# A change to a kernel

A Trainium2 kernel in raw Bass. Each change is traced through the code before it is run; then its result is given, and at the end why.

## The inputs

From the reference program:

~~~python
kernel_name = 'mk_adaln_attn_ffn_d1_seqx_r4_40bc87'
~~~

The reference program's inputs, by name, type and shape:

~~~text
x: float32 [64, 64, 1024]
cond_128: float32 [64, 128]
fside_S_0: float32 [64]
L0_cond_W0: float32 [128, 128]
L0_cond_b0: float32 [128]
L0_cond_W1: float32 [128, 128]
L0_cond_b1: float32 [128]
L0_cond_W2: float32 [128, 8]
L0_cond_b2: float32 [8]
L0_cond_weight: float32 [8, 64, 64, 1]
L0_cond_bias_k: float32 [8, 64]
L0_attn_Wq: float32 [1024, 32, 32]
L0_attn_bq: float32 [32, 32]
L0_attn_Wk: float32 [1024, 32, 1]
L0_attn_bk: float32 [32, 1]
L0_attn_Wv: float32 [1024, 32, 1]
L0_attn_bv: float32 [32, 1]
L0_cond2_weight: float32 [64, 16, 9]
L0_cond2_c_weight: float32 [64, 128]
L0_ffn_packed_weight: uint8 [512, 1024]
L0_ffn_scale: float32 []
L0_ffn_zero_point: float32 []
L0_ffn_bias: float32 [1024]
~~~

## The kernel

This version passes the check below. Parts that the changes do not touch are left out, as marked.

~~~python
import concourse.bass as bass
from concourse import mybir
from contextlib import ExitStack
F32 = mybir.dt.float32
F32R = mybir.dt.float32r
I32 = mybir.dt.int32
U8 = mybir.dt.uint8
U16 = mybir.dt.uint16
ALU = mybir.AluOpType
ACT = mybir.ActivationFunctionType
AX = mybir.AxisListType
P = 128
B, S, D = 64, 64, 1024
DH, NH = 32, 32
KE = 8
R = D // P
G, CG = 4, 16
TAPS, PAD = 9, 4
UB = 4
TU = 2
UT = UB * S
TN = UB // TU
NU = B // UB
NT = NU * TU
SLOTS = 16
SLICES = P // KE
W3 = 3 * DH
MW = P + 1
HALF = D // 2
ZLIM = 1000.0
NXT = 2
NXN = 3
NZ = 7
NP = NU + 1
AT = {}
NCOLS = 0
# ... lines 37 to 39 left out
def block_program(nc, xt_in, xc_in, cols, mix_w, wq, wvk, conv_w, ctx_w, packed_t, xn_in, bias_in, out):
    ctx = ExitStack()
    with ctx:
        def sb(name, shape, dt=F32):
            return ctx.enter_context(nc.sbuf_tensor(name, shape, dt))
        def ps(name):
            return ctx.enter_context(nc.psum_tensor(name, [P, 512], F32))
        def sem(name):
            return ctx.enter_context(nc.semaphore(name))
        xt = sb("xt", [P, NXT, R, UT])
        xn = sb("xn", [P, NXN, TU, D])
        bias_n = sb("bias_n", [P, D])
        xc = sb("xc", [P, 2, UB, G, MW])
        o_c = sb("o_c", [P, 2, UB, G, DH])
        c_hi = sb("c_hi", [P, UB, G, MW], F32R)
# ... lines 55 to 109 left out
        def qkv(a):
            return p_sm[a % 2][:, 0:TU * W3].rearrange("p (t w) -> p t w", t=TU)
        def z_ps(a):
            if a in (2, 3):
                return p_f[1][:, 0:TU * W3]
            if a in (5, 6):
                return p_sm[1][:, TU * W3:2 * TU * W3]
            return p_sm[(a + (a >= NZ)) % 2][:, TU * W3:2 * TU * W3]
        def z_sb(a):
            return z_own[:, a % NZ, :, :] if a % NZ < 3 else z_late[:, a % NZ - 3, :, :]
        def top(a):
            return p_sm[a % 2][:, TU * W3:TU * W3 + TU * DH].rearrange("p (t d) -> p t d", t=TU)
        def num(a):
            return p_sm[a % 2][:, TU * W3 + TU * DH:TU * W3 + 2 * TU * DH].rearrange("p (t d) -> p t d", t=TU)
        def o_val(k):
            if k < TU:
                return o_first[:, k, 1:P + 1].rearrange("p (d j) -> p d j", j=4)[:, :, 0]
            return o_sb[:, (k // TU) % 2, k % TU, :]
        def copies(p, g):
            return ((p_f[0], p_ut[0], p_ut[1], p_f[0]), (p_f[0], p_sm[0]) * 2)[p][g][:, 0:TN * MW].rearrange("p (n m) -> p n m", n=TN)
        def col3(a):
            return p_sm[a % 2][:, 4 * W3:5 * W3]
        o_dram = nc.dram_tensor("o_dram", [NU, UT, DH], F32).ap()
# ... lines 133 to 140 left out
        s_x = [sem(f"s_xt{i}") for i in range(NXT)]
        s_xn = [sem(f"s_xn{i}") for i in range(NXN)]
        s_bias = sem("s_bias")
        s_xc = [sem(f"s_xcl{i}") for i in range(2)]
        s_out = [sem(f"s_out{i}") for i in range(NXN)]
        s_ow = sem("s_ow")
        s_oc = [sem(f"s_oc{i}") for i in range(2)]
# ... lines 148 to 178 left out
        s_top = sem("s_top")
        s_score = sem("s_score")
        s_sub = sem("s_sub")
        s_exp = sem("s_exp")
        s_den = sem("s_den")
        s_pv = sem("s_pv")
        s_num = sem("s_num")
        s_rden = sem("s_rden")
        s_o = sem("s_o")
        s_xo = sem("s_xo")
        s_xb = sem("s_xb")
        s_add = sem("s_add")
        s_ch = sem("s_ch")
        s_cl = sem("s_cl")
        s_conv = sem("s_conv")
        s_u = sem("s_u")
        s_ut = sem("s_ut")
        s_uh = sem("s_uh")
        s_ul = sem("s_ul")
        s_f = sem("s_f")
        s_res = sem("s_res")
        block = ctx.enter_context(nc.Block())
        def unit_of(p):
            return max(p - 1, 0)
        def batches(p):
            return range(TN * p, TN * p + TN) if p < TU else range(UB)
        def added(p, g):
            return G * p + g + 1 if p < TU else TU * G + 3 * (G * (p - TU) + g + 1)
        def rows_of(v, p, g):
            n = batches(p)
            return v[:, n[0]:n[-1] + 1, g, :]
        def columns(v, p):
            return v[:, 0:len(batches(p)) * P]
        def ut_view(v, p, g):
            n = batches(p)
            return v[:, unit_of(p) % 2, :, n[0] * S:n[-1] * S + S].rearrange("p r (n g c) -> p g n r c", n=len(n), g=G)[:, g, :, :, :]
        def weights(nibble, half):
            return w_ffn[:, :, 512 * half:512 * half + 512].rearrange("p r (q e) -> p r q e", e=2)[:, :, :, nibble]
        Z_SLOT = (1, 6)
        CONV_SLOT = (3, 5, 8, 10)
        UT_SLOT = (7, 9, 11, 12)
        MIX_SLOT = 13
        @block.sync
        def _(eng):
            def load_x(u):
                if u >= NXT:
                    eng.wait_ge(s_z, u - NXT + 1)
                eng.dma_start(xt[:, u % NXT, :, :], xt_in[u]).then_inc(s_x[u % NXT], 16)
            def load_n(u):
                if u >= NXN:
                    eng.wait_ge(s_out[u % NXN], 32 * (u // NXN))
                eng.dma_start(xn[:, u % NXN, :, :], xn_in[u].rearrange("t p l -> p t l")).then_inc(s_xn[u % NXN], 16)
            def load_c(u):
                if u >= 2:
                    eng.wait_ge(s_cl, G * u)
                eng.dma_start(xc[:, u % 2, :, :, :], xc_in[u]).then_inc(s_xc[u % 2], 16)
            def store(k):
                u, t = k // TU, k % TU
                eng.wait_ge(s_res, 2 * k + 2)
                eng.dma_start(out[u, t], xn[:, u % NXN, t, :]).then_inc(s_out[u % NXN], 16)
            def save_o(a, t):
                eng.wait_ge(s_o, TU * a + t + 1)
                eng.dma_start(o_dram[a, t * P:(t + 1) * P, :], o_sb[:, a % 2, t, :]).then_inc(s_ow, 16)
            def spread_o(a):
                eng.wait_ge(s_ow, 32 * a)
                eng.wait_ge(s_add, added(max(a - 1, 1), G - 1))
                for r in range(R):
                    eng.dma_start(o_c[r * CG:(r + 1) * CG, a % 2, :, :, :].rearrange("c n g d -> c (n g) d"),
                                  o_dram[a].rearrange("(k c) d -> c k d", c=CG)).then_inc(s_oc[a % 2], 16)
            def load_wq(n, r, c, at):
                eng.dma_start(wq_home[c][:, at:at + len(r) * D], wq[:, r[0]:r[-1] + 1, :]).then_inc(s_wq[n], 16)
            eng.dma_start(cols_sb[:, :], cols).then_inc(s_small, 16)
            eng.dma_start(w3[:, :, DH:W3], wvk).then_inc(s_wvk, 16)
            load_wq(0, (0, 1), 0, 0)
            load_wq(1, (2, 3), 1, 0)
            load_x(0)
            load_wq(2, (4, 5), 2, 0)
            load_wq(3, (6,), 3, 0)
            load_wq(4, (7,), 3, D)
            eng.dma_start(packed[:, :, :], packed_t).then_inc(s_pk, 16)
            eng.wait_ge(s_w3, 2)
            load_x(1)
            eng.dma_start(cw[:, :, :, :], conv_w).then_inc(s_cw, 16)
            eng.dma_start(ctx_sb[:, :, :], ctx_w).then_inc(s_ctx, 16)
            load_x(2)
            load_c(0)
            load_x(3)
            eng.wait_ge(s_w3, 4)
            load_n(0)
            eng.dma_start(bias_n[:, :], bias_in).then_inc(s_bias, 16)
            load_x(4)
            load_c(1)
            load_x(5)
            for i in range(1, NU + 2):
                d = i - 2
                if 0 <= d - 1 < NU:
                    store(TU * (d - 1) + 1)
                if 2 <= i and i + 5 < NU:
                    load_x(i + 5)
                if i < NU:
                    save_o(i, 0)
                    if 2 <= i < NU - 1:
                        load_c(i + 1)
                    save_o(i, 1)
                    if i == 1:
                        load_x(6)
                    spread_o(i)
                    if i == 1:
                        load_c(2)
                    if i < NXN:
                        eng.wait_ge(s_w3, 2 * i + 4)
                    load_n(i)
                if 0 <= d < NU:
                    store(TU * d)
            store(NT - 1)
            for n in range(NXN):
                eng.wait_ge(s_out[n], 32 * len(range(n, NU, NXN)))
        @block.gpsimd
        def _(eng):
            eng.memset(ident[:, :], 0.0).then_inc(s_ident, 1)
            eng.wait_ge(s_ident, 1)
# ... lines 300 to 304 left out
            eng.wait_ge(s_wq[2], 16)
            eng.tensor_tensor(heads[:, :, 0:NH // 2], heads[:, :, 0:NH // 2], heads[:, :, NH // 2:NH], ALU.add).then_inc(s_half, 1)
            eng.wait_ge(s_nib, 1)
            eng.wait_ge(s_zp, 5)
            eng.tensor_scalar(weights(0, 1), low4[:, :, 256:512], zp[:, 4:5], None, ALU.add).then_inc(s_wfp, 1)
            eng.wait_ge(s_cw, 16)
            eng.tensor_copy(cw_hi[:, :, :, :], cw[:, :, :, :]).then_inc(s_cwh, 1)
            eng.wait_ge(s_cwh, 1)
            eng.tensor_tensor(cw_lo[:, :, :, :], cw[:, :, :, :], cw_hi[:, :, :, :].bitcast(F32), ALU.subtract).then_inc(s_cwl, 1)
            def add_o(p, g):
                b = unit_of(p)
                x4 = xc[:, b % 2, :, g, 1:MW].rearrange("p n (d j) -> p n d j", j=4)
                x0 = xc[:, b % 2, :, g, 0:P].rearrange("p n (d j) -> p n d j", j=4)
                o = o_c[:, b % 2, :, g, :]
                if g == 0:
                    eng.wait_ge(s_xc[b % 2], 16 * (b // 2 + 1))
                    eng.wait_ge(s_oc[b % 2], 16 * R * ((b + 1) // 2))
                else:
                    eng.wait_ge(s_add, added(p, g - 1))
                eng.tensor_tensor(x4[:, :, :, 0:3], x4[:, :, :, 0:3], o.unsqueeze(3).broadcast_to([P, UB, DH, 3]), ALU.add).then_inc(s_add, 1)
                eng.tensor_tensor(x4[0:64, :, :, 3], x4[0:64, :, :, 3], o[0:64], ALU.add).then_inc(s_add, 1)
                eng.wait_ge(s_add, added(p, g) - 2)
                eng.tensor_tensor(x0[64:P, :, :, 0], x0[64:P, :, :, 0], o[64:P], ALU.add).then_inc(s_add, 1)
            def c_low(p, g):
                if p >= TU:
                    eng.wait_ge(s_add, added(p, min(g + 1, G - 1)))
                eng.wait_ge(s_ch, G * p + g + 1)
                if p >= TU:
                    eng.wait_ge(s_conv, G * (p - 1) + g + 1)
                eng.tensor_tensor(rows_of(c_lo, p, g), rows_of(xc[:, unit_of(p) % 2, :, :, :], p, g),
                                  rows_of(c_hi, p, g).bitcast(F32), ALU.subtract).then_inc(s_cl, 1)
            def x_bias(k):
                u = k // TU
                if k % TU == 0 and u:
                    eng.wait_ge(s_add, added(u + 1, G - 1))
                eng.wait_ge(s_xn[u % NXN], 16 * (u // NXN + 1))
                if k == 0:
                    eng.wait_ge(s_bias, 16)
                x = xn[:, u % NXN, k % TU, :]
                eng.tensor_tensor(x, x, bias_n[:, :], ALU.add).then_inc(s_xb, 1)
            def x_o(k):
                u, t = k // TU, k % TU
                eng.wait_ge(s_xb, k + 1)
                eng.wait_ge(s_o, k + 1)
                runs = xn[:, u % NXN, t, :].rearrange("p (d e) -> p d e", d=DH)
                eng.tensor_tensor(runs, runs, o_val(k).unsqueeze(2).broadcast_to([P, DH, D // DH]), ALU.add).then_inc(s_xo, 1)
            for p in range(NP):
                if p < TU:
                    for g in range(G):
                        c_low(p, g)
                    x_bias(p)
                    x_o(p)
                else:
                    add_o(p, 0)
                    add_o(p, 1)
                    if p > TU:
                        c_low(p, 0)
                    add_o(p, 2)
                    if p > TU:
                        c_low(p, 1)
                    add_o(p, 3)
                    if p > TU:
                        c_low(p, 2)
                        c_low(p, 3)
                    for t in range(TU):
                        x_bias(TU * unit_of(p) + t)
                        x_o(TU * unit_of(p) + t)
        @block.scalar
        def _(eng):
            eng.dma_start(mixw, mix_w).then_inc(s_mw, 16)
            for n, bias in enumerate((b0_sb, b1_sb)):
                eng.wait_ge(s_pe0, n + 1)
                eng.activation(h_sb[:, n, :], p_sm[0][:, 64 * n:64 * n + 64], ACT.Gelu, bias=bias).then_inc(s_act0, 1)
            eng.wait_ge(s_att, 2)
            eng.activation(att[:, 1, :], att[:, 0, :], ACT.Exp, scale=-1.0, bias=att_s[:, 0:1], accum_out=att_s[:, 1:2]).then_inc(s_act0, 1)
            for j in range(4):
                eng.wait_ge(s_mixed, j + 1)
                eng.activation(mix_t[:, :, CG * j:CG * j + CG].rearrange("p t s -> p s t"),
                               p_mixed[j][:, :].rearrange("p (s t) -> p s t", t=NT), ACT.Copy).then_inc(s_mixt, 1)
            def convert_weights(half, part):
                eng.wait_ge(s_nib, half + 1)
                eng.wait_ge(s_zp, 5)
                eng.activation(weights(half, part), (low4, packed)[half][:, :, 256 * part:256 * part + 256], ACT.Identity, bias=zp[:, 4:5]).then_inc(s_wf, 1)
            def z_copy(a):
                eng.wait_ge(s_z, a + 1)
                if a >= NZ:
                    eng.wait_ge(s_mix, a - NZ + 1)
                if a == 0:
                    for t in range(TU):
                        ins = eng.activation(z_sb(0)[:, t, :], p_conv[t][:, 0:W3], ACT.Copy)
                    ins.then_inc(s_zc, 1)
                else:
                    eng.activation(z_sb(a).rearrange("p t w -> p (t w)"), z_ps(a), ACT.Copy).then_inc(s_zc, 1)
            def exp(a, t):
                eng.wait_ge(s_sub, TU * a + t + 1)
                flat = prob[:, t, :, :].rearrange("p d e -> p (d e)")
                eng.activation(flat, flat, ACT.Exp, scale=float(DH) ** -0.5).then_inc(s_exp, 1)
            def c_high(p, g):
                eng.wait_ge(s_add, added(p, g))
                if p >= TU:
                    eng.wait_ge(s_conv, G * (p - 1) + g + 1)
                eng.activation(rows_of(c_hi, p, g), rows_of(xc[:, unit_of(p) % 2, :, :, :], p, g), ACT.Copy).then_inc(s_ch, 1)
            def u_copy(p, g):
                eng.wait_ge(s_conv, G * p + g + 1)
                if G * p + g >= 2:
                    eng.wait_ge(s_ut, G * p + g - 1)
                for i, n in enumerate(batches(p)):
                    bat = UB * unit_of(p) + n
                    ins = eng.activation(u_sb[:, g % 2, i * P:(i + 1) * P], p_conv[g % 2][:, i * P:(i + 1) * P], ACT.Identity,
                                         bias=u_bias[:, g, bat:bat + 1], scale=sc)
                ins.then_inc(s_u, 1)
            def u_high(p, g):
                eng.wait_ge(s_ut, G * p + g + 1)
                b = unit_of(p)
                if b >= 2:
                    eng.wait_ge(s_f, 4 * (b - 1))
                eng.activation(ut_view(u_hi, p, g), columns(p_ut[g % 2], p).rearrange("p (n r c) -> p n r c", n=len(batches(p)), r=R), ACT.Copy).then_inc(s_uh, 1)
            eng.wait_ge(s_ident, 2)
            eng.activation(sel[:, :, :, :], ident[:, :].rearrange("p (q c) -> p q c", c=CG).unsqueeze(2).broadcast_to([P, TN * G, R, CG]), ACT.Copy).then_inc(s_sel, 1)
            z_copy(0)
            convert_weights(0, 0)
            z_copy(1)
            exp(0, 0)
            eng.wait_ge(s_cb, 1)
            eng.wait_ge(s_cbs, 1)
            for g in range(G):
                eng.activation(u_bias[:, g, :], p_ut[0][:, B * g:B * g + B], ACT.Identity, bias=cbs[:, g:g + 1], scale=sc).then_inc(s_ub, 1)
            convert_weights(1, 0)
            exp(0, 1)
            z_copy(2)
            eng.wait_ge(s_ub, G)
            c_high(0, 0)
            c_high(0, 1)
            c_high(0, 2)
            c_high(0, 3)
            u_copy(0, 0)
            u_copy(0, 1)
# ... lines 442 to 447 left out
            convert_weights(1, 1)
            c_high(1, 0)
            c_high(1, 1)
            exp(1, 0)
            c_high(1, 2)
            c_high(1, 3)
            z_copy(3)
            u_copy(1, 0)
            u_copy(1, 1)
            u_high(1, 0)
            u_copy(1, 2)
            exp(1, 1)
            u_high(1, 1)
            u_copy(1, 3)
            u_high(1, 2)
            u_high(1, 3)
            z_copy(4)
            exp(2, 0)
            exp(2, 1)
            z_copy(5)
            for p in range(TU, NP):
                b = unit_of(p)
                a = b + 1
                c_high(p, 0)
                c_high(p, 1)
                if b > 1 and a < NU:
                    exp(a, 0)
                c_high(p, 2)
                u_copy(p, 0)
                if b > 1 and a < NU:
                    exp(a, 1)
                c_high(p, 3)
                u_copy(p, 1)
                if 1 < b < NU - 5:
                    z_copy(b + 5)
                u_high(p, 0)
                u_copy(p, 2)
                u_high(p, 1)
                if b == 1:
                    z_copy(6)
                u_copy(p, 3)
                u_high(p, 2)
                u_high(p, 3)
        @block.vector
        def _(eng):
            eng.wait_ge(s_small, 16)
            eng.wait_ge(s_pe0, 3)
            eng.scalar_tensor_tensor(out=att[:, 0, :], in0=p_sm[0][0:B, 128:128 + KE], scalar=-1.0, in1=b2_sb, op0=ALU.mult, op1=ALU.subtract).then_inc(s_att, 1)
            eng.wait_ge(s_att, 1)
            eng.tensor_reduce(att_s[:, 0:1], att[:, 0, :], AX.X, ALU.min).then_inc(s_att, 1)
            eng.wait_ge(s_act0, 3)
            eng.reciprocal(att_s[:, 2:3], att_s[:, 1:2]).then_inc(s_att, 1)
            eng.wait_ge(s_att, 3)
            eng.tensor_scalar(att_r[:, :, :], att[:, 1, :].unsqueeze(1).broadcast_to([B, SLICES, KE]), att_s[:, 2:3], None, ALU.mult).then_inc(s_att, 1)
            eng.wait_ge(s_pe0, 4)
            eng.tensor_tensor(att_t[:, :, :], p_sm[0][:, 192:192 + B].unsqueeze(1).broadcast_to([P, 4, B]),
                              own.unsqueeze(2).broadcast_to([P, 4, B]), ALU.mult).then_inc(s_att, 1)
            def sum_heads(n, r, c, at, count=NH):
                eng.wait_ge(s_wq[n], 16)
                eng.tensor_reduce(w3[:, r[0]:r[-1] + 1, 0:DH],
                                  wq_home[c][:, at:at + len(r) * D].rearrange("p (t d h) -> p t d h", t=len(r), h=NH)[:, :, :, 0:count],
                                  AX.X, ALU.add).then_inc(s_w3, len(r))
            sum_heads(0, (0, 1), 0, 0)
            eng.wait_ge(s_pe0, 5)
# ... lines 512 to 522 left out
            eng.wait_ge(s_zp, 3)
            eng.tensor_tensor(zp[:, 3:4], zp[:, 2:3], zero, ALU.subtract).then_inc(s_zp, 1)
            eng.tensor_scalar(zp[:, 4:5], zp[:, 2:3], -1.0, None, ALU.mult).then_inc(s_zp, 1)
            eng.wait_ge(s_zp, 4)
# ... lines 527 to 529 left out
            eng.wait_ge(s_rest, 1)
            eng.tensor_tensor(rest_lo[:, :], rest, rest_hi[:, :].bitcast(F32), ALU.subtract).then_inc(s_rest, 1)
            sum_heads(2, (4,), 2, 0)
            eng.wait_ge(s_half, 1)
# ... lines 534 to 536 left out
            def down(v):
                return v.unsqueeze(2).broadcast_to([P, DH, DH])
            def along(v):
                return v.unsqueeze(1).broadcast_to([P, DH, DH])
            def bias_of_qkv(a):
                if a == 0:
                    eng.wait_ge(s_col, 1)
                for t in range(TU):
                    eng.scalar_tensor_tensor(out=qkv_bias[:, t, :], in0=col3(a if a else 1), scalar=mix_bias[:, TU * a + t:TU * a + t + 1],
                                             in1=bias3[:, :], op0=ALU.mult, op1=ALU.add).then_inc(s_qb, 1)
                if a == 0:
                    eng.tensor_copy(col3(0), col3(1)).then_inc(s_colc, 1)
            def softmax_top(a):
                eng.wait_ge(s_mix, a + 1)
                if a:
                    bias_of_qkv(a)
                eng.wait_ge(s_qb, TU * (a + 1))
                eng.tensor_tensor(k_sb[:, :, :], qkv(a)[:, :, 2 * DH:W3], qkv_bias[:, :, 2 * DH:W3], ALU.add).then_inc(s_qkv, 1)
                eng.tensor_tensor(qkv(a)[:, :, 0:2 * DH], qkv(a)[:, :, 0:2 * DH], qkv_bias[:, :, 0:2 * DH], ALU.add).then_inc(s_qkv, 1)
                q, k = qkv(a)[:, :, 0:DH], k_sb[:, :, :]
                eng.wait_ge(s_qkv, 2 * a + 1)
                for dst, op in ((k_max, ALU.max), (k_min, ALU.min)):
                    eng.tensor_reduce(dst[:, :], k, AX.X, op).then_inc(s_top, 1)
                eng.wait_ge(s_qkv, 2 * a + 2)
                for n, (dst, src) in enumerate(((top(a), k_max), (top2[:, :, :], k_min))):
                    eng.wait_ge(s_top, 5 * a + n + 1)
                    eng.tensor_tensor(dst, q, src[:, :].unsqueeze(2).broadcast_to([P, TU, DH]), ALU.mult).then_inc(s_top, 1)
                eng.wait_ge(s_top, 5 * a + 4)
                eng.tensor_tensor(top(a), top(a), top2[:, :, :], ALU.max).then_inc(s_top, 1)
            def score(a, t):
                eng.tensor_tensor(prob[:, t, :, :], down(qkv(a)[:, t, 0:DH]), along(k_sb[:, t, :]), ALU.mult).then_inc(s_score, 1)
            def subtract(a, t):
                eng.wait_ge(s_score, TU * a + t + 1)
                eng.wait_ge(s_top, 5 * a + 5)
                eng.tensor_tensor(prob[:, t, :, :], prob[:, t, :, :], down(top(a)[:, t, :]), ALU.subtract).then_inc(s_sub, 1)
            def sum_exp(a, t):
                eng.wait_ge(s_exp, TU * a + t + 1)
                eng.tensor_reduce(den[:, t, :], prob[:, t, :, :], AX.X, ALU.add).then_inc(s_den, 1)
            def times_v(a, t):
                eng.wait_ge(s_den, TU * a + t + 1)
                eng.tensor_tensor(prob[:, t, :, :], prob[:, t, :, :], along(qkv(a)[:, t, DH:2 * DH]), ALU.mult).then_inc(s_pv, 1)
            def sum_v(a, t):
                eng.wait_ge(s_pv, TU * a + t + 1)
                eng.tensor_reduce(num(a)[:, t, :], prob[:, t, :, :], AX.X, ALU.add).then_inc(s_num, 1)
            def divide(a, t):
                k = TU * a + t
                eng.reciprocal(rden[:, t, :], den[:, t, :]).then_inc(s_rden, 1)
                eng.wait_ge(s_num, k + 1)
                eng.wait_ge(s_rden, k + 1)
                if a == 0:
                    eng.wait_ge(s_oz, 1)
                    eng.tensor_tensor(o_first[:, t, 1:P + 1].rearrange("p (d j) -> p d j", j=4), num(0)[:, t, :].unsqueeze(2).broadcast_to([P, DH, 4]),
                                      rden[:, t, :].unsqueeze(2).broadcast_to([P, DH, 4]), ALU.mult).then_inc(s_o, 1)
                    return
                if a >= 3:
                    eng.wait_ge(s_xo, TU * (a - 1))
                    eng.wait_ge(s_ow, 32 * (a - 2))
                eng.tensor_tensor(o_val(k), num(a)[:, t, :], rden[:, t, :], ALU.mult).then_inc(s_o, 1)
            def add_first(p, g):
                if p == 0 and g == 0:
                    eng.wait_ge(s_xc[0], 16)
                eng.wait_ge(s_rep, G * p + g + 1)
                x = rows_of(xc[:, 0, :, :, :], p, g)
                eng.tensor_tensor(x, copies(p, g), x, ALU.add).then_inc(s_add, 1)
            def c_low(p, g):
                eng.wait_ge(s_ch, G * p + g + 1)
                eng.wait_ge(s_conv, G * (p - 1) + g + 1)
                eng.tensor_tensor(rows_of(c_lo, p, g), rows_of(xc[:, unit_of(p) % 2, :, :, :], p, g),
                                  rows_of(c_hi, p, g).bitcast(F32), ALU.subtract).then_inc(s_cl, 1)
            def u_low(p, g):
                eng.wait_ge(s_uh, G * p + g + 1)
                eng.tensor_tensor(ut_view(u_lo, p, g), columns(p_ut[g % 2], p).rearrange("p (n r c) -> p n r c", n=len(batches(p)), r=R),
                                  ut_view(u_hi, p, g).bitcast(F32), ALU.subtract).then_inc(s_ul, 1)
            def finish(k, half):
                eng.wait_ge(s_f, 2 * k + half + 1)
                if half == 0:
                    eng.wait_ge(s_xo, k + 1)
                    eng.wait_ge(s_xb, k + 1)
                x = xn[:, (k // TU) % NXN, k % TU, 512 * half:512 * half + 512]
                eng.tensor_tensor(x, p_f[half][:, :], x, ALU.add).then_inc(s_res, 1)
            def attend(a, t):
                sum_exp(a, t)
                times_v(a, t)
                sum_v(a, t)
                divide(a, t)
            def scores(a):
                softmax_top(a)
                for t in range(TU):
                    score(a, t)
                    subtract(a, t)
            bias_of_qkv(0)
            eng.wait_ge(s_pk, 16)
# ... lines 629 to 631 left out
            eng.tensor_scalar(pairs, pairs, 4, 0x0F0F, ALU.logical_shift_right, ALU.bitwise_and).then_inc(s_nib, 1)
            scores(0)
            attend(0, 0)
            sum_exp(0, 1)
            add_first(0, 0)
            add_first(0, 1)
            times_v(0, 1)
            add_first(0, 2)
            add_first(0, 3)
            sum_v(0, 1)
            divide(0, 1)
            softmax_top(1)
            u_low(0, 0)
            add_first(1, 0)
            u_low(0, 1)
            add_first(1, 1)
            u_low(0, 2)
            u_low(0, 3)
            add_first(1, 2)
            add_first(1, 3)
            score(1, 0)
            subtract(1, 0)
            score(1, 1)
            subtract(1, 1)
            sum_exp(1, 0)
            finish(0, 0)
            u_low(1, 0)
            times_v(1, 0)
            u_low(1, 1)
            sum_v(1, 0)
            divide(1, 0)
            u_low(1, 2)
            u_low(1, 3)
            sum_exp(1, 1)
            finish(0, 1)
            times_v(1, 1)
            sum_v(1, 1)
            divide(1, 1)
            softmax_top(2)
            finish(1, 0)
            score(2, 0)
            subtract(2, 0)
            score(2, 1)
            subtract(2, 1)
            finish(1, 1)
            sum_exp(2, 0)
            times_v(2, 0)
            c_low(TU, 0)
            sum_v(2, 0)
            c_low(TU, 1)
            divide(2, 0)
            sum_exp(2, 1)
            c_low(TU, 2)
            times_v(2, 1)
            c_low(TU, 3)
            sum_v(2, 1)
            divide(2, 1)
            for g in range(G):
                u_low(TU, g)
            for i in range(3, NU + 2):
                a, b, d = i, i - 1, i - 2
                if d > 1:
                    finish(TU * d - 1, 1)
                if a < NU:
                    scores(a)
                finish(TU * d, 0)
                if a < NU:
                    attend(a, 0)
                    attend(a, 1)
                finish(TU * d, 1)
                if b < NU:
                    u_low(b + 1, 0)
                    u_low(b + 1, 1)
                finish(TU * d + 1, 0)
                if b < NU:
                    u_low(b + 1, 2)
                    u_low(b + 1, 3)
            finish(NT - 1, 1)
        @block.tensor
        def _(eng):
            mm = eng.matmul
            def keep_busy(bank, n):
                for _ in range(n):
                    mm(bank[:, 0:P], ones[:, :], ones[:, :], start=True, stop=True)
            def project(a, t, half=None):
                if t == 0 and not half:
                    eng.wait_ge(s_x[a % NXT], 16 * (a // NXT + 1))
                    if a == 1:
                        eng.wait_ge(s_colc, 1)
                    if a in (3, 6):
                        eng.wait_ge(s_zc, a)
                    if a == 4:
                        eng.wait_ge(s_add, TU * G)
                    if a in (4, 5):
                        eng.wait_ge(s_o, TU * (a - 3))
                    if a >= NZ:
                        eng.wait_ge(s_o, TU * (a - 4))
                for r in range(R) if half is None else range(4 * half, 4 * half + 4):
                    last = mm(z_ps(a)[:, t * W3:(t + 1) * W3], xt[:, a % NXT, r, t * P:(t + 1) * P], w3[:, r, :], start=(r == 0), stop=(r == R - 1))
                if t == TU - 1 and half != 0:
                    last.then_inc(s_z, 1)
            def mix(a):
                eng.wait_ge(s_zc, a + 1 if a < 2 else 5 if a == 2 else min(a + 4, NU))
                if a >= 2:
                    eng.wait_ge(s_o, TU * (a - 1))
                for t in range(TU):
                    for h in range(2):
                        rows = slice(h * S, h * S + S)
                        last = mm(qkv(a)[rows, t, :], mix_t[rows, TU * a + t, :], z_sb(a)[rows, t, :], start=True, stop=True)
                last.then_inc(s_mix, 1)
            def conv(p, g):
                if p == 0 and g == 0:
                    eng.wait_ge(s_cwl, 1)
                if G * p + g >= 2:
                    eng.wait_ge(s_u, G * p + g - 1)
                eng.wait_ge(s_cl, G * p + g + 1)
                n = 0
                for shift in range(2):
                    for w, src in ((cw_hi, c_hi), (cw_hi, c_lo), (cw_lo, c_hi)):
                        last = mm(columns(p_conv[g % 2], p), w[:, shift, g, :], rows_of(src, p, g)[:, :, shift:shift + P], start=(n == 0), stop=(n == 5))
                        n += 1
                last.then_inc(s_conv, 1)
            def transpose_u(p, g):
                eng.wait_ge(s_u, G * p + g + 1)
                if G * p + g >= 2:
                    eng.wait_ge(s_ul, G * p + g - 1)
                else:
                    eng.wait_ge(s_add, g + 2)
                for n in range(len(batches(p))):
                    last = eng.transpose(p_ut[g % 2][:, n * P:(n + 1) * P], u_sb[:, g % 2, n * P:(n + 1) * P], ident[:, :])
                last.then_inc(s_ut, 1)
            def product(k, half, r, u, **flags):
                t = k % TU
                return mm(p_f[half][:, :], u[:, (k // TU) % 2, r, t * P:(t + 1) * P], w_ffn[:, r, 512 * half:512 * half + 512], **flags)
            def open_bank(k, half):
                if k:
                    eng.wait_ge(s_res, 2 * k + half - 1)
                elif half == 0:
                    eng.wait_ge(s_add, TU * G - 1)
                else:
                    eng.wait_ge(s_zc, 4)
                product(k, half, 0, u_hi, start=True, stop=False)
            def linear(k, slot):
                half, n = slot // 4, slot % 4
                if slot == 0:
                    if k == 0:
                        eng.wait_ge(s_wf, 2)
                        eng.wait_ge(s_rest, 2)
                    eng.wait_ge(s_ul, G * (k + 1 if k < TU else k // TU + 2))
                    open_bank(k, 0)
                for r in (2 * n, 2 * n + 1):
                    if r:
                        product(k, half, r, u_hi, start=False, stop=False)
                    if r < R - 1:
                        product(k, half, r, u_lo, start=False, stop=False)
                    else:
                        if half == 0:
                            if k == 0:
                                eng.wait_ge(s_wf, 3)
                                eng.wait_ge(s_wfp, 1)
                            open_bank(k, 1)
                            with eng.If(inexact != 0):
                                for q in range(R):
                                    for u in (u_hi, u_lo):
                                        for w in (rest_hi, rest_lo):
                                            for h in range(2):
                                                mm(p_f[h][:, :], u[:, (k // TU) % 2, q, (k % TU) * P:(k % TU) * P + P],
                                                   w[:, :].unsqueeze(1).broadcast_to([P, 4, P]), start=False, stop=False)
                        product(k, half, r, u_lo, start=False, stop=True).then_inc(s_f, 1)
# ... lines 801 to 822 left out
            keep_busy(p_conv[0], 7)
            eng.wait_ge(s_x[0], 16)
            eng.wait_ge(s_wvk, 16)
            eng.wait_ge(s_b3, 1)
# ... lines 827 to 849 left out
            def copy_o(p, g):
# ... lines 851 to 855 left out
                if p or g == 3:
                    eng.wait_ge(s_add, 1 if p == 0 else max(G, G + g - 1))
                for n in range(TN):
                    for h in range(2):
# ... lines 860 to 877 left out
            project(3, 0, 1)
            for slot in range(SLOTS // 2):
                linear(0, slot)
                if slot < 2:
                    project(3, 1, slot)
                if slot == 1:
                    conv(1, 0)
                if slot == 2:
                    conv(1, 1)
                if slot == 3:
                    transpose_u(1, 0)
                    conv(1, 2)
                if slot == 4:
                    transpose_u(1, 1)
                    conv(1, 3)
                if slot == 5:
                    transpose_u(1, 2)
                    project(4, 0)
                if slot == 6:
                    transpose_u(1, 3)
                    project(4, 1)
            for slot in range(SLOTS // 2):
                linear(1, slot)
                if slot == 0:
                    mix(2)
            project(5, 0)
            project(5, 1)
            project(6, 0)
            conv(2, 0)
            conv(2, 1)
            transpose_u(2, 0)
            conv(2, 2)
            project(6, 1)
            transpose_u(2, 1)
            conv(2, 3)
            transpose_u(2, 2)
            transpose_u(2, 3)
            mix(3)
            for d in range(1, NU):
                for slot in range(SLOTS):
                    linear(TU * d + slot // 8, slot % 8)
                    if d + 1 < NU:
                        if slot in UT_SLOT:
                            transpose_u(d + 2, UT_SLOT.index(slot))
                        if slot in CONV_SLOT:
                            conv(d + 2, CONV_SLOT.index(slot))
                    if d + 6 < NU and slot in Z_SLOT:
                        project(d + 6, Z_SLOT.index(slot))
                    if d + 3 < NU and slot == MIX_SLOT:
                        mix(d + 3)
def kernel(**inputs):
    import numpy as np
    from concourse import bacc
    from concourse.bass_utils import run_bass_kernel_spmd
    def arr(name):
        return np.asarray(inputs[name])
    x = arr("x")
    x_t = x.reshape(NU, UT, P, R).transpose(0, 2, 3, 1)
    x_pad = np.concatenate([np.zeros((B, S, PAD), np.float32), x, np.zeros((B, S, R - PAD), np.float32)], axis=2)
    x_c = x_pad.reshape(NU, UB, G, CG, MW, R).transpose(0, 5, 3, 1, 2, 4)
    taps = arr("L0_cond2_weight").reshape(G, CG, CG, TAPS).transpose(3, 2, 0, 1)
    conv_w = np.zeros((R, CG, 2, G, R, CG), np.float32)
    for r in range(R):
        for r_out in range(R):
# ... lines 942 to 945 left out
    mixb[0:KE] = np.tile(arr("L0_cond_bias_k"), (1, 2))
# ... lines 947 to 951 left out
    own = (np.arange(P)[:, None] // KE % 4 == np.arange(4)).astype(np.float32)
    def rows(v):
        return np.broadcast_to(v.reshape(1, -1), (P, v.size))
    small = {"cond": arr("cond_128").T, "w0": arr("L0_cond_W0"), "w1": arr("L0_cond_W1"), "w2": arr("L0_cond_W2"),
             "b0": arr("L0_cond_b0").reshape(P, 1), "b1": arr("L0_cond_b1").reshape(P, 1),
             "cbias": np.tile(arr("fside_S_0").reshape(G, CG).T, (R, 1)),
             "scale": rows(arr("L0_ffn_scale")), "zero": rows(arr("L0_ffn_zero_point")), "own": own, "b2": rows(arr("L0_cond_b2")),
             "mixb": mixb, "brow": brow}
    ctx_w = arr("L0_cond2_c_weight").T.reshape(P, G, 1, CG)
# ... lines 961 to 974 left out
    for name, a in arrays.items():
        arrays[name] = a = np.ascontiguousarray(a)
        args[name] = nc.dram_tensor(name + "_in", a.shape, mybir.dt.from_np(a.dtype), kind="ExternalInput").ap()
    args["out"] = nc.dram_tensor("out_0", (NU, TU, P, D), F32, kind="ExternalOutput").ap()
# ... lines 979 to 982 left out
~~~

## The check

Each version is built for the chip and then run in the instruction-level simulator with its race detector on. The run must end, and the outputs must be finite and agree with the reference within bounds. A version can fail by a data race, a semaphore race, a deadlock, NaN or inf, wrong values, a read of memory that it has not written, or a refusal by the build. The simulator fills memory that was never written with NaN and refuses most reads of bytes that still belong to an earlier tile. The race detector takes semaphore waits and drains, with what follows from them, as order. Queue order serves between TensorE's matmuls and transposes, except in the row-tile case below; on another engine it does not order a compute instruction's write after an earlier compute instruction's read, whatever the distance. It also counts as data races, when nothing orders them, two engines on one PSUM bank and 32-partition quadrant, reads included; two matmuls from different row tiles of one tiling mode into one bank and quadrant; and two Pool instructions in which different Q7 cores both read or both write the same 16 partitions, the cores being counted from each operand's start partition. A wait on an engine's compute instruction covers its earlier compute instructions. Most reads of SBUF or PSUM bytes last written under another tensor's name are refused, padding included.

## Change 1, to the kernel above

~~~diff
--- before.py
+++ after.py
@@ -188,6 +188,7 @@
         s_xo = sem("s_xo")
         s_xb = sem("s_xb")
         s_add = sem("s_add")
+        s_edge = sem("s_edge")
         s_ch = sem("s_ch")
         s_cl = sem("s_cl")
         s_conv = sem("s_conv")
@@ -203,7 +204,7 @@
         def batches(p):
             return range(TN * p, TN * p + TN) if p < TU else range(UB)
         def added(p, g):
-            return G * p + g + 1 if p < TU else TU * G + 3 * (G * (p - TU) + g + 1)
+            return G * p + g + 1 if p <= TU else 3 * G + 3 * (G * (p - 3) + g + 1)
         def rows_of(v, p, g):
             n = batches(p)
             return v[:, n[0]:n[-1] + 1, g, :]
@@ -214,10 +215,10 @@
             return v[:, unit_of(p) % 2, :, n[0] * S:n[-1] * S + S].rearrange("p r (n g c) -> p g n r c", n=len(n), g=G)[:, g, :, :, :]
         def weights(nibble, half):
             return w_ffn[:, :, 512 * half:512 * half + 512].rearrange("p r (q e) -> p r q e", e=2)[:, :, :, nibble]
-        Z_SLOT = (1, 6)
-        CONV_SLOT = (3, 5, 8, 10)
-        UT_SLOT = (7, 9, 11, 12)
-        MIX_SLOT = 13
+        Z_SLOT = (0, 2)
+        CONV_SLOT = (3, 5, 7, 9)
+        UT_SLOT = (6, 8, 10, 12)
+        MIX_SLOT = 6
         @block.sync
         def _(eng):
             def load_x(u):
@@ -242,7 +243,7 @@
             def spread_o(a):
                 eng.wait_ge(s_ow, 32 * a)
                 eng.wait_ge(s_add, added(max(a - 1, 1), G - 1))
-                for r in range(R):
+                for r in range(R if a > 1 else R // 2):
                     eng.dma_start(o_c[r * CG:(r + 1) * CG, a % 2, :, :, :].rearrange("c n g d -> c (n g) d"),
                                   o_dram[a].rearrange("(k c) d -> c k d", c=CG)).then_inc(s_oc[a % 2], 16)
             def load_wq(n, r, c, at):
@@ -277,14 +278,12 @@
                     load_x(i + 5)
                 if i < NU:
                     save_o(i, 0)
-                    if 2 <= i < NU - 1:
-                        load_c(i + 1)
                     save_o(i, 1)
+                    spread_o(i)
                     if i == 1:
                         load_x(6)
-                    spread_o(i)
-                    if i == 1:
-                        load_c(2)
+                    if i < NU - 1:
+                        load_c(i + 1)
                     if i < NXN:
                         eng.wait_ge(s_w3, 2 * i + 4)
                     load_n(i)
@@ -322,6 +321,8 @@
                 else:
                     eng.wait_ge(s_add, added(p, g - 1))
                 eng.tensor_tensor(x4[:, :, :, 0:3], x4[:, :, :, 0:3], o.unsqueeze(3).broadcast_to([P, UB, DH, 3]), ALU.add).then_inc(s_add, 1)
+                if p == TU:
+                    return
                 eng.tensor_tensor(x4[0:64, :, :, 3], x4[0:64, :, :, 3], o[0:64], ALU.add).then_inc(s_add, 1)
                 eng.wait_ge(s_add, added(p, g) - 2)
                 eng.tensor_tensor(x0[64:P, :, :, 0], x0[64:P, :, :, 0], o[64:P], ALU.add).then_inc(s_add, 1)
@@ -363,9 +364,8 @@
                     if p > TU:
                         c_low(p, 1)
                     add_o(p, 3)
-                    if p > TU:
-                        c_low(p, 2)
-                        c_low(p, 3)
+                    c_low(p, 2)
+                    c_low(p, 3)
                     for t in range(TU):
                         x_bias(TU * unit_of(p) + t)
                         x_o(TU * unit_of(p) + t)
@@ -401,6 +401,8 @@
                 eng.activation(flat, flat, ACT.Exp, scale=float(DH) ** -0.5).then_inc(s_exp, 1)
             def c_high(p, g):
                 eng.wait_ge(s_add, added(p, g))
+                if p == TU and g == 0:
+                    eng.wait_ge(s_edge, 2)
                 if p >= TU:
                     eng.wait_ge(s_conv, G * (p - 1) + g + 1)
                 eng.activation(rows_of(c_hi, p, g), rows_of(xc[:, unit_of(p) % 2, :, :, :], p, g), ACT.Copy).then_inc(s_ch, 1)
@@ -462,24 +464,29 @@
             u_high(1, 2)
             u_high(1, 3)
             z_copy(4)
+            eng.wait_ge(s_ow, 32)
+            eng.wait_ge(s_add, TU * G)
+            for r in range(R // 2, R):
+                eng.dma_start(o_c[r * CG:(r + 1) * CG, 1, :, :, :].rearrange("c n g d -> c (n g) d"),
+                              o_dram[1].rearrange("(k c) d -> c k d", c=CG)).then_inc(s_oc[1], 16)
             exp(2, 0)
-            exp(2, 1)
             z_copy(5)
             for p in range(TU, NP):
                 b = unit_of(p)
                 a = b + 1
                 c_high(p, 0)
-                c_high(p, 1)
-                if b > 1 and a < NU:
-                    exp(a, 0)
+                if b > 1:
+                    c_high(p, 1)
+                if a < NU:
+                    exp(a, 1)
+                if b == 1:
+                    c_high(p, 1)
+                if 1 < b < NU - 5:
+                    z_copy(b + 5)
                 c_high(p, 2)
                 u_copy(p, 0)
-                if b > 1 and a < NU:
-                    exp(a, 1)
                 c_high(p, 3)
                 u_copy(p, 1)
-                if 1 < b < NU - 5:
-                    z_copy(b + 5)
                 u_high(p, 0)
                 u_copy(p, 2)
                 u_high(p, 1)
@@ -487,7 +494,11 @@
                     z_copy(6)
                 u_copy(p, 3)
                 u_high(p, 2)
+                if b > 1 and a + 1 < NU:
+                    exp(a + 1, 0)
                 u_high(p, 3)
+                if b == 1:
+                    exp(3, 0)
         @block.vector
         def _(eng):
             eng.wait_ge(s_small, 16)
@@ -598,6 +609,12 @@
                 eng.wait_ge(s_rep, G * p + g + 1)
                 x = rows_of(xc[:, 0, :, :, :], p, g)
                 eng.tensor_tensor(x, copies(p, g), x, ALU.add).then_inc(s_add, 1)
+            def add_edges():
+                eng.wait_ge(s_xc[1], 16)
+                eng.wait_ge(s_oc[1], 16 * R)
+                for rows, at in ((slice(0, 64), 1), (slice(64, P), 0)):
+                    x = xc[rows, 1, :, :, at:at + P].rearrange("p n g (d j) -> p n g d j", j=4)[:, :, :, :, 3 * at]
+                    eng.tensor_tensor(x, x, o_c[rows, 1, :, :, :], ALU.add).then_inc(s_edge, 1)
             def c_low(p, g):
                 eng.wait_ge(s_ch, G * p + g + 1)
                 eng.wait_ge(s_conv, G * (p - 1) + g + 1)
@@ -672,36 +689,45 @@
             score(2, 0)
             subtract(2, 0)
             score(2, 1)
+            add_edges()
             subtract(2, 1)
             finish(1, 1)
             sum_exp(2, 0)
+            c_low(TU, 0)
             times_v(2, 0)
-            c_low(TU, 0)
+            c_low(TU, 1)
             sum_v(2, 0)
-            c_low(TU, 1)
             divide(2, 0)
-            sum_exp(2, 1)
-            c_low(TU, 2)
-            times_v(2, 1)
-            c_low(TU, 3)
-            sum_v(2, 1)
-            divide(2, 1)
-            for g in range(G):
-                u_low(TU, g)
+            attend(2, 1)
+            u_low(TU, 0)
+            u_low(TU, 1)
+            softmax_top(3)
+            u_low(TU, 2)
+            u_low(TU, 3)
+            score(3, 0)
+            subtract(3, 0)
             for i in range(3, NU + 2):
                 a, b, d = i, i - 1, i - 2
                 if d > 1:
                     finish(TU * d - 1, 1)
                 if a < NU:
-                    scores(a)
+                    score(a, 1)
+                    subtract(a, 1)
+                    attend(a, 0)
                 finish(TU * d, 0)
                 if a < NU:
-                    attend(a, 0)
                     attend(a, 1)
                 finish(TU * d, 1)
+                if a + 1 < NU:
+                    softmax_top(a + 1)
                 if b < NU:
                     u_low(b + 1, 0)
+                if a + 1 < NU:
+                    score(a + 1, 0)
+                if b < NU:
                     u_low(b + 1, 1)
+                if a + 1 < NU:
+                    subtract(a + 1, 0)
                 finish(TU * d + 1, 0)
                 if b < NU:
                     u_low(b + 1, 2)
@@ -911,16 +937,17 @@
             transpose_u(2, 1)
             conv(2, 3)
             transpose_u(2, 2)
+            mix(3)
             transpose_u(2, 3)
-            mix(3)
             for d in range(1, NU):
+                conv_slot, ut_slot = ((6, 8, 10, 12), (9, 11, 13, 14)) if d == 1 else (CONV_SLOT, UT_SLOT)
                 for slot in range(SLOTS):
                     linear(TU * d + slot // 8, slot % 8)
                     if d + 1 < NU:
-                        if slot in UT_SLOT:
-                            transpose_u(d + 2, UT_SLOT.index(slot))
-                        if slot in CONV_SLOT:
-                            conv(d + 2, CONV_SLOT.index(slot))
+                        if slot in ut_slot:
+                            transpose_u(d + 2, ut_slot.index(slot))
+                        if slot in conv_slot:
+                            conv(d + 2, conv_slot.index(slot))
                     if d + 6 < NU and slot in Z_SLOT:
                         project(d + 6, Z_SLOT.index(slot))
                     if d + 3 < NU and slot == MIX_SLOT:
~~~

### Trace

1. Hunks, in order.
- New semaphore `s_edge`.
- `added` gives p = 2 one s_add count per group.
- `Z_SLOT`, `CONV_SLOT`, `UT_SLOT` and `MIX_SLOT` move TensorE work in the steady loop.
- `spread_o(1)` on sync keeps 4 of its 8 DMAs. `load_x(6)` and `load_c` move behind `spread_o`.
- Pool `add_o` returns after its first add at p = 2.
- Pool now runs `c_low(2, 2)` and `c_low(2, 3)` (c_lo, s_cl).
- Scalar `c_high(2, 0)` waits for s_edge. Scalar issues the other 4 DMAs into o_c slot 1 (s_oc[1]). `exp` and `z_copy` are reordered.
- Vector gains `add_edges` (xc slot 1). It loses `c_low(TU, 2)` and `c_low(TU, 3)`. Softmax of a + 1 starts one half earlier.
- TensorE: `mix(3)` goes before `transpose_u(2, 3)`, and d = 1 has its own slots.

2. Does `added` still match the increments? p = 0 and 1 give 1..8 from `add_first`. p = 2 gives 9..12, one per `add_o` up to the new `return`. p = 3, g = 0 gives 12 + 3 = 15, and its three adds bring 13, 14, 15; `added(p, g) - 2` = 13 is the first of them. The last, p = 16, g = 3, gives 12 + 3·56 = 180, and 12 + 14·12 = 180 are made. The counts agree.

3. Do `add_edges` and Pool's remaining add cover the old sum without overlap? Pool writes columns 1+4d to 3+4d on all partitions. `add_edges` writes 1+4d+3 on partitions 0–63 and 4d on 64–127. These are disjoint columns and equal the old second and third adds. Both inputs of each edge add start on the same partition (0 or 64), so they share a quadrant, and three free dims suffice. Its inputs are awaited: `s_xc[1]` ≥ 16 and `s_oc[1]` ≥ 16·8 = 128. Readers: c_high(2, 0) waits s_edge ≥ 2, and the later c_high and c_low instructions follow it through scalar order and s_ch. Nothing is missing there.

4. s_oc[1] is now filled from two queues: 4·16 on sync and 4·16 on scalar. Can 128 be reached otherwise? The next increments are spread_o(3). It waits s_ow ≥ 96, which comes after save_o(3), hence after divide(3) on vector, which is behind add_edges; it also waits s_add ≥ 12, behind Pool's wait. So 128 means all eight. Scalar's `s_ow` ≥ 32 means both halves of save_o(1), since save_o(2) is issued after sync's own wait for 32. Source and full destination are covered.

5. Sync order: does spread_o(1) ahead of load_x(6) and load_c(2) block anything it needs? It waits s_ow 32 and s_add 8. Those need attention 1 and copies for p = 1, which use xt units 0 and 1 and xc slot 0, already loaded. For i = 2, spread_o(2) waits s_ow 64 and s_add 8, then load_c(3) waits s_cl ≥ 12. For i = 3, s_add ≥ 12 is waited before load_c(4), whose s_cl ≥ 16 concerns p = 3; p = 3 uses unit 2, loaded at i = 1. No cycle shows.

6. Split of c_low at p = 2. All of it increments s_cl, and TensorE consumes it by count:
`eng.wait_ge(s_cl, G * p + g + 1)` in conv, so conv(2, 0..3) wait 9, 10, 11, 12.
Vector makes c_low(2, 0) after sum_exp(2, 0), and c_low(2, 1) after times_v(2, 0). Pool makes c_low(2, 2) and c_low(2, 3).
Is Pool's c_low(2, 2) held behind vector's two? Its waits: s_add ≥ added(2, 3) = 12, s_ch ≥ 4·2+2+1 = 11, s_conv ≥ 4·1+2+1 = 7.
- s_add 12 is Pool's own add_o(2, 3).
- s_ch 11 is scalar c_high(2, 2). Before it on scalar: c_high(2, 0), exp(2, 1), c_high(2, 1). exp(2, 1) waits s_sub ≥ 6, which is subtract(2, 1) on vector, earlier than both c_low there. c_high(2, 2) itself waits s_add 11 and s_conv 7.
- s_conv 7 is conv(1, 2), whose s_cl wait is 7.
None of these follows vector c_low(2, 0) or c_low(2, 1). The old body had all four on vector in one order, so count and group agreed.

7. Consequence. With s_cl at 8, vector may still be in finish(1, 1), sum_exp(2, 0) or times_v(2, 0), while Pool's c_low(2, 2) raises s_cl to 9. Then conv(2, 0) passes its wait and streams `rows_of(c_lo, 2, 0)`, which c_low(2, 0) has not written for this pass. The wait for 9 can be met by either engine's increment, and so can the wait for 10. The engines have separate instruction streams, ordered only by semaphores, as the Trainium skill's architecture page states, so Pool's lateness by timing is no order.

8. Could c_low(2, 3) supply an order? It waits s_ch 12, i.e. c_high(2, 3), which scalar reaches after u_copy(2, 0), which waits s_conv ≥ 9. That is conv(2, 0), whose own wait is the ambiguous one. It places c_low(2, 3) after conv(2, 0) but does nothing for c_low(2, 2). The suspicion stands.

9. Is the same mixing present at other handovers? Pool c_low(1, 3) to vector c_low(2, 0): the latter needs s_ch 9, i.e. c_high(2, 0), behind u_copy(1, 3) on scalar, which waits s_conv 8 and so s_cl 8. Pool c_low(3, 0) needs s_ch 13, behind u_copy(2, 3) and s_conv 12, so all twelve increments. Those boundaries are ordered; only the interior of p = 2 is not.

10. exp order: (2, 0), (2, 1), (3, 0), then p = 3 gives (3, 1), (4, 0). Vector reduces in that order and subtracts (2, 0), (2, 1), (3, 0), (3, 1). s_sub and s_exp counts match. score(3, 0) rewrites prob[:, 0] after sum_v(2, 0), whose s_num is waited in divide(2, 0). The write is ordered.

11. TensorE slots. mix(3) waits s_zc ≥ 7: z_copy(6), which scalar reaches after u_high(2, 1) and u_copy(2, 2); transposes (2, 0), (2, 1) and conv(2, 2) are issued before. No cycle. For d = 1, project(7) at slots 0 and 2 writes p_sm[0] after s_o ≥ 6 (attention 2), and mix(4) at slot 6 waits s_zc ≥ 8, hence z_copy(7), which sits behind exp(3, 1) only. Vector's softmax_top(4) comes after finish(2, 1), which needs slot 7 of linear(2), after mix(4). A middle d = 5: mix(8) waits s_o ≥ 14, attention 6, the same bank; settled.

12. Weighing. Steps 2–5 and 9–11 close. Copy_o and part of kernel are left out, but none of the s_cl producers or waits at p = 2 is among them. The fault is at conv(2, 0), conv(2, 1) and conv(2, 2): s_cl is counted up by vector and Pool with no order, on every schedule. The unordered read of c_lo follows from the same ambiguous wait, so the semaphore race is the likelier first report, with a data race on c_lo second.

Verdict before the run: it fails with a semaphore race (chance of passing: 5 in 100).

### Result

The version failed with a semaphore race.

~~~text
SemaphoreRace: PE (I-3836) waits for semaphore $171 s_cl >= 9, which can be met by DVE (I-2318) (incremented it to 9) and also by Pool (I-486) (incremented it to 11): on hardware the wait may pass after either.
~~~

## Trying a fix

Step 7 found it: PE's conv(2, 0) waits for `s_cl` 9, which DVE's c_low(2, 0) brings, while Pool's 11 is c_low(2, 2), unordered after DVE's. Pool must wait for 10 before c_low(2, 2); that also settles conv(2, 1).

~~~diff
--- before.py
+++ after.py
@@ -365,4 +365,6 @@
                         c_low(p, 1)
                     add_o(p, 3)
+                    if p == TU:
+                        eng.wait_ge(s_cl, G * p + 2)
                     c_low(p, 2)
                     c_low(p, 3)
~~~

Pool's increments to 11 and 12 now follow both Vector increments, so the waits for 9 and 10 have one source and the split stays. The new wait needs c_high(2, 1), exp(2, 1) and Vector work through times_v(2, 0), none of which needs Pool past add_o(2, 1), so no cycle appears. The remaining risk is a hidden fault in the moved softmax, the edge adds or the two-queue loads; the printed waits there seem to close. Chance of passing: 83 in 100.

The patched version passed the check.

The run confirms that the wait for 10 cures the fault; the patched version was not run on a chip. The split stays, but Pool's `c_low(2, 2)`, and the `c_low(2, 3)`, `x_bias(2)` and `x_o(2)` behind it, can no longer overtake Vector's `c_low(2, 1)`. A semaphore of its own for Vector's two increments, awaited by `conv(2, 0)` and `conv(2, 1)`, would avoid that order. The counts of the other waits on `s_cl` from p = 2 on would then fall by two.

## Why change 1 failed

The rule comes from the message: a wait that either of two unordered increments can meet may pass after either. In the kernel before the change, vector alone made all four p = 2 increments, in group order, so count and group agreed.

A result on a chip could be wrong. The engines are ordered only through semaphores, as the Trainium skill's architecture page says, so `conv(2, 0)` could read old `c_lo` values (not run).

The trace in hindsight. The forecast before the run of change 1 was right. Steps 6 and 7 decided it, and their finding that neither of vector's two `c_low` calls orders Pool's `c_low(2, 2)` holds: the patched version supplies that order and passes.

Step 11 is false where it says z_copy(7) "sits behind exp(3, 1) only". At p = 3 scalar also issues `c_high(3, 0)` and `c_high(3, 1)` first; these wait for s_add 15 and 18 and s_conv 9 and 10. Those convolutions are issued before the d loop, and the Pool adds need nothing behind `mix(4)`, so the conclusion stands.

Step 7 is false where it lists `times_v(2, 0)` among the places vector may be with `s_cl` at 8: the change puts `c_low(TU, 0)` before `times_v(2, 0)`. The other two, `finish(1, 1)` and `sum_exp(2, 0)`, are enough for its conclusion.

The result bears out the suspicion kept in step 8. No deciding step rested on left-out lines.

To carry over. When two engines raise one counting semaphore, check for each wait whether an increment that it does not count could help to meet it. Such an increment is safe when it is ordered after the wait, or after the increments that the wait counts.
